# A change to a kernel

A Trainium2 kernel in Tile for eight cores. Each change is traced through the code before it is run; then its result is given, and at the end why.

## The inputs

From the reference program:

~~~python
kernel_name = 'mk_audio_tower_d1_tok_aud1d512_400009'
~~~

The reference program's inputs, by name, type and shape, before any split over the cores:

~~~text
x: bfloat16 [32, 160000]
L0_attn_W_Q: bfloat16 [8, 512, 64]
L0_attn_W_K: bfloat16 [8, 512, 64]
L0_attn_W_V: bfloat16 [8, 512, 64]
L0_attn_W_G: bfloat16 [512, 512]
L0_attn_W_O: bfloat16 [512, 512]
L0_attn_gn_weight: bfloat16 [512]
L0_attn_gn_bias: bfloat16 [512]
L0_ffn_W: bfloat16 [256, 512]
L0_ffn_B_param: bfloat16 [256, 512]
L0_ffn_attn_cos: bfloat16 [256, 512]
L0_ffn_attn_sin: bfloat16 [256, 512]
L0_ffn_proj_cos_w: bfloat16 [512, 256]
L0_ffn_proj_sin_w: bfloat16 [512, 256]
~~~

## The kernel

This version passes the check below. Lines that stand in the diff are not repeated here, as marked.

~~~python
import math
from contextlib import ExitStack
import numpy as np
import ml_dtypes
from concourse import mybir
import concourse.bass as bass
BF = mybir.dt.bfloat16
F32 = mybir.dt.float32
I32 = mybir.dt.int32
I16 = mybir.dt.int16
ACT = mybir.ActivationFunctionType
ALU = mybir.AluOpType
AX = mybir.AxisListType.X
NB, S, D, H, DH, NN = 4, 313, 512, 8, 64, 256
P = 105
SP = 315
TP = 106
FC = np.array([0.0, 0.1532, 0.2637, 0.3713, 0.4763, 0.5776, 0.6745, 0.7654, 0.8473, 0.9168, 0.9685, 0.9965])
FS = np.array([0.1111, 0.2217, 0.3315, 0.4394, 0.5444, 0.646, 0.7424, 0.8305, 0.9064, 0.9641, 0.9959])
NE, NO = len(FC), len(FS)
NK = NE + NO
NJ = 16
XMAX = math.sqrt(511.0)
TURN = 65536.0
def input_shard_spec():
    r = ("core_a", "core_b", "hbm")
    return {
        "x": (r, None),
        "L0_ffn_W": (None, r),
        "L0_ffn_B_param": (None, r),
        "L0_ffn_attn_cos": (None, r),
        "L0_ffn_attn_sin": (None, r),
    }
def _interp():
    xs = XMAX * np.cos(np.linspace(0, np.pi / 2, 700))
    w = np.sin(np.linspace(0, np.pi / 2, 500))
    pts, mats = [], []
    for f, nodes, off in ((np.cos, FC, 0.0), (np.sin, FS, 0.5)):
        target = f(np.outer(xs, w))
        lw = np.linalg.lstsq(f(np.outer(xs, nodes)), target, rcond=None)[0]
        xj = (np.arange(NJ) + off) / (NJ - 0.5) * XMAX * 1.5
        b = f(np.outer(xj, w))
        c = np.linalg.solve(b @ b.T + (7e-5) ** 2 * len(w) * np.eye(NJ), b @ lw.T)
        pts.append(xj)
        mats.append(c)
    return pts, mats
def _consts():
    k = np.arange(D)[:, None].astype(np.float64)
    t = np.arange(D)[None, :].astype(np.float64)
    dct = np.cos(np.pi * (2.0 * t + 1.0) * k / (2.0 * D)) * np.sqrt(2.0 / D)
    dct[0] = np.sqrt(1.0 / D)
    sv = (np.arange(0, DH, 2) + 0.4 * DH) / (1.4 * DH)
    pos = np.arange(SP).astype(np.float64)
    scale = sv[None, :] ** (pos / 512.0)[:, None]
    inv = 1.0 / 10000.0 ** (np.arange(DH // 2) / (DH // 2))
    ang = pos[:, None] * inv[None, :]
    tabs = []
    for sc in (scale, 1.0 / scale):
        for fn in (np.cos, np.sin):
# ... lines 60 to 78 stand in the diff
        xpos=bf(xpos),
        dm=bf(dm),
        ident=bf(np.eye(128)),
        fconst=np.ascontiguousarray(fconst).astype(np.float32),
    )
def kernel(tc, ins, outs):
    nc = tc.nc
    V, A, G, T = nc.vector, nc.scalar, nc.gpsimd, nc.tensor
    out = outs[0]
    groups = [list(range(8))]
    cst = {k: nc.inline_tensor(v, name=k) for k, v in _consts().items()}
# ... lines 90 to 107 stand in the diff
            nc.sync.dma_start(out=xn_[:, 0:2], in_=ins["x"][b, 0:2 * P * D].rearrange("(t p d) -> p t d", p=P, d=D))
# ... lines 109 to 154 stand in the diff
        s = keep.tile([128, 4, SP], BF, name="s")
        def prepare_weights():
# ... lines 157 to 171 stand in the diff
            for o in others:
                tc.add_manual_dep(inst.ins, o.ins.name, dep, reason="activation table phase")
            return inst
        def new_phase():
            ph_e.append([])
            ph_s.append([])
        def in_e(inst):
            if len(ph_s) > 1:
                after(inst, ph_s[-2])
            ph_e[-1].append(inst)
        def in_s(inst):
            after(inst, ph_e[-1])
            ph_s[-1].append(inst)
        def rstd_of(var, shape):
            n = shape[1]
            ve = small.tile(shape, F32, name="ve%d" % n)
            V.tensor_scalar(ve[:], var, 1e-5, None, ALU.add)
            r = small.tile(shape, F32, name="rs%d" % n)
            V.tensor_scalar(r[:].bitcast(I32), ve[:].bitcast(I32), -0.5, 1597463007.0, ALU.mult, ALU.add)
            q = small.tile(shape, F32, name="rq%d" % n)
            for _ in range(3):
                V.tensor_tensor(q[:], r[:], r[:], ALU.mult)
                V.scalar_tensor_tensor(q[:], q[:], -0.5, ve[:], ALU.mult, ALU.mult)
                V.scalar_tensor_tensor(r[:], q[:], 1.5, r[:], ALU.add, ALU.mult)
# ... lines 196 to 205 stand in the diff
            for t in range(3):
                st = small.tile([P, 6], F32, name="st" + tag)
                V.bn_stats(st[:], src[:, t])
                V.bn_aggr(mv[:, t], st[:])
            r = rstd_of(mv[:, :, 1], [P, 3])
            return mv, r
        def front(b, xn_, res):
            xT = a1.tile([128, 4, SP], BF, name="xT")
# ... lines 214 to 220 stand in the diff
            mv, r = layernorm_stats(h, "1")
            xln = a1.tile([P, 3, D], BF, name="xln")
            for t in range(3):
                V.tensor_scalar(xln[:, t], h[:, t], mv[:, t, 0:1], r[:, t:t + 1], ALU.subtract, ALU.mult)
            yield
            xnT = a1.tile([128, 4, SP], BF, name="xnT")
            transposed(xnT, xln)
            qk = []
            for wi, w in enumerate((wq, wk)):
# ... lines 230 to 236 stand in the diff
                pc = a1.tile([128, 2, 2, SP], BF, name="pc")
                pq = a1.tile([128, 2, 2, SP], BF, name="pq")
                flat = lambda ap: ap.rearrange("p e g s -> p (e g) s")
                V.tensor_tensor(flat(pc[:]), flat(raw[:]), xpos[:, 2 * wi].unsqueeze(1).to_broadcast([128, 4, SP]), ALU.mult)
                V.tensor_tensor(flat(pq[:]), flat(raw[:]), xpos[:, 2 * wi + 1].unsqueeze(1).to_broadcast([128, 4, SP]), ALU.mult)
                dst = a2.tile([128, 2, 2, SP], BF, name="qk%d" % wi)
                E = G if wi else V
                E.tensor_tensor(dst[:, 0], pc[:, 0], pq[:, 1], ALU.subtract)
                E.tensor_tensor(dst[:, 1], pc[:, 1], pq[:, 0], ALU.add)
                qk.append(dst)
# ... lines 247 to 253 stand in the diff
            res += [h, qk[0], qk[1], v, xnT]
# ... lines 255 to 261 stand in the diff
                in_e(A.activation(th[:], ps[:, :SP], ACT.Tanh, scale=0.5))
                V.scalar_tensor_tensor(sw[:, m], th[:], 1.0, ps[:, :SP], ALU.add, ALU.mult)
            return sw
        def scores(pr, q, k, sm):
# ... lines 266 to 272 stand in the diff
                        T.matmul(pss[j][:P, :S], lhsT=q[r0:r0 + 32, e, g, t * P:(t + 1) * P], rhs=k[r0:r0 + 32, e, g, 0:S], start=e == 0, stop=e == 1)
                for j in range(2):
                    hd = 2 * pr + j
                    V.reduce_max(nm[:, j, t:t + 1], pss[j][:P, :S], axis=AX, negate=True)
                    in_e(A.activation(pbufs[hd % 4][:, t, 0:S], pss[j][:P, :S], ACT.Exp, bias=nm[:, j, t:t + 1], accum_out=sm[:, t, hd:hd + 1]))
        def pv(pr, v, yu):
# ... lines 279 to 296 stand in the diff
            smf = sm[:].rearrange("p t h -> p (t h)")
            ri = small.tile([P, 24], F32, name="ri")
            V.reciprocal(ri[:], smf)
            sq = b1.tile([P, 24, DH], BF, name="sq")
            V.tensor_tensor(sq[:], yuf, yuf, ALU.mult)
            va = small.tile([P, 24], F32, name="va")
            V.reduce_sum(va[:], sq[:], axis=AX)
            V.tensor_tensor(va[:], va[:], ri[:], ALU.mult)
            V.scalar_tensor_tensor(va[:], va[:], 1.0 / DH, ri[:], ALU.mult, ALU.mult)
            rg = rstd_of(va[:], [P, 24])
            V.tensor_tensor(rg[:], rg[:], ri[:], ALU.mult)
            yn = b1.tile([P, 3, D], BF, name="yn")
# ... lines 309 to 315 stand in the diff
                    m = 2 * j + a
# ... lines 317 to 323 stand in the diff
            mv, r = layernorm_stats(h, "2")
            A.activation(h2a[:], h[:], ACT.Copy)
# ... lines 326 to 332 stand in the diff
        def tables():
            mine = prep1.tile([128, NK, 2, 128], BF, name="mine")
            nt = nat[:].rearrange("p i j d -> p i (j d)")
            w0 = prep1.tile([128, 128], F32, name="w0")
            V.scalar_tensor_tensor(w0[:], nt[:, 0], -1.0, nt[:, 0], ALU.mult, ALU.max)
            V.tensor_scalar(w0[:], w0[:], 1.0, None, ALU.add)
            V.reciprocal(w0[:], w0[:])
            nc.sync.dma_start(out=wdr[:, :], in_=w0[:])
            trig = prep1.tile([128, 2, 128], F32, name="trig")
            for i, ph in enumerate((0.25, 0.0)):
                y = prep1.tile([128, 128], F32, name="by%d" % i)
                V.tensor_scalar(y[:], nt[:, 1], 1.0 / (2 * math.pi), ph, ALU.mult, ALU.add)
                yi = prep1.tile([128, 128], I32, name="byi%d" % i)
                V.tensor_copy(yi[:], y[:])
                V.tensor_tensor(y[:], y[:], yi[:], ALU.subtract)
                in_s(A.activation(trig[:, i], y[:], ACT.Sin, scale=6.283185))
            oms = []
# ... lines 350 to 363 stand in the diff
            V.tensor_tensor(ab[:, 0], nt[:, 2], trig[:, 0], ALU.mult)
            V.tensor_tensor(ab[:, 1], nt[:, 3], trig[:, 1], ALU.mult)
# ... lines 366 to 379 stand in the diff
                    for (k0, k1, q) in ((0, NE, 0), (NE, NK, 2)):
                        kn = k1 - k0
                        V.tensor_tensor(
                            mine[:, k0:k1, :, n0:n0 + 8],
                            ps[:, :, k0:k1].rearrange("p n k -> p k n").unsqueeze(2).to_broadcast([128, kn, 2, 8]),
                            abT[:, q:q + 2, n0:n0 + 8].unsqueeze(1).to_broadcast([128, kn, 2, 8]),
                            ALU.mult)
                if c == 1:
                    yield
            with tc.collective(replica_groups=groups, shared_outs=[wall[:, :, :, :]], sems=1) as cc:
                (recv,) = cc.sems
                inc = cc.remote_dma_broadcast_einops(wall[:, :, :, :], mine[:].rearrange("p k o n -> p (k o n)"), remote_sem=recv, repeat="R (j d) f -> S j R d f", sizes={"j": 2})
                cc.wait_inc(recv, inc, acquire=[wall[:, :, :, :]])
# ... lines 393 to 447 stand in the diff
                    next(it)
                except StopIteration:
# ... lines 450 to 513 stand in the diff
~~~

## The check

Each version is built for the chip and then run in the instruction-level simulator with its race detector on. The run must end, and the outputs must be finite and agree with the reference within bounds. A version can fail by a data race, a semaphore race, a deadlock, NaN or inf, wrong values, a read of memory that it has not written, or a refusal by the build. The simulator fills memory that was never written with NaN and refuses most reads of bytes that still belong to an earlier tile. Tile gives a tile its slot at its first write; tiles of one tag take their slots in the order in which the code first writes them, while other ready work may be reordered; a deadlock over slots is found when the kernel is built. The race detector takes semaphore waits and drains, with what follows from them, as order. Queue order serves between TensorE's matmuls and transposes, except in the row-tile case below; on another engine it does not order a compute instruction's write after an earlier compute instruction's read, whatever the distance. It also counts as data races, when nothing orders them, two engines on one PSUM bank and 32-partition quadrant, reads included; two matmuls from different row tiles of one tiling mode into one bank and quadrant; and two Pool instructions in which different Q7 cores both read or both write the same 16 partitions, the cores being counted from each operand's start partition. A wait on an engine's compute instruction covers its earlier compute instructions. Most reads of SBUF or PSUM bytes last written under another tensor's name are refused, padding included.

## Change 1, to the kernel above

~~~diff
--- before.py
+++ after.py
@@ -60,19 +60,15 @@
             tabs.append(np.tile((fn(ang) * sc).T, (4, 1)))
     xpos = np.stack(tabs, axis=1)
     gam = 1.0 - np.exp(np.linspace(math.log(1.0 / 32), math.log(1.0 / 512), H))
-    p = np.arange(P)
-    tt = (np.arange(3)[None, :] * P + p[:, None])
-    s = np.arange(SP)
-    dist = np.abs(tt[:, :, None] - s[None, None, :])
-    dm = gam[None, :, None, None] ** dist[:, None]
-    dm = dm * (tt < S)[:, None, :, None]
+    dist = np.abs(np.arange(5 * P)[None, :] - 2 * P - np.arange(P)[:, None])
+    dm = gam[None, :, None] ** dist[:, None]
     pts, mats = _interp()
     cm = np.zeros((32, NK))
     cm[:NJ, :NE] = mats[0]
     cm[NJ:, NE:] = mats[1]
     sc = np.concatenate(pts) / (2 * np.pi)
     ph = np.concatenate([np.full(NJ, 0.25), np.zeros(NJ)])
-    fconst = np.concatenate([np.tile(cm, (4, 1)), np.tile(sc, 4)[:, None], np.tile(ph, 4)[:, None], np.eye(128)], axis=1)
+    fconst = np.concatenate([np.tile(cm, (4, 1)), np.tile(sc, 4)[:, None], np.tile(ph, 4)[:, None], 6.283185 * np.tile(ph, 4)[:, None], np.eye(128)], axis=1)
     bf = lambda a: np.ascontiguousarray(a).astype(ml_dtypes.bfloat16)
     return dict(
         dct=bf(dct.T),
@@ -90,18 +86,27 @@
     MF = NK * 2 * 128
     wall = nc.dram_tensor("wall", [2, 8, 64, MF], BF)
     wdr = nc.dram_tensor("wdr", [128, 128], F32)
-    gath = [[nc.dram_tensor("gath%d_%d" % (b, t), [P, 8, D], BF) for t in range(3)] for b in range(NB)]
-    st_ = ExitStack()
-    pool = lambda name, bufs: st_.enter_context(tc.sbuf_pool(name=name, bufs=bufs, reuse_waits="tile"))
-    with st_:
+    gath = [[nc.dram_tensor("gath%d_%d" % (b, t), [P, 8, D], BF) for t in range(3)] for b in range(NB - 1)]
+    left, right = ExitStack(), ExitStack()
+    def pool(name, bufs, side="left"):
+        return (left if side == "left" else right).enter_context(tc.sbuf_pool(name=name, bufs=bufs, side=side, reuse_waits="tile"))
+    with left:
         keep, k2, small = pool("keep", 1), pool("k2", 2), pool("small", 4)
-        a2, a1, b2, b1 = pool("a2", 2), pool("a1", 1), pool("b2", 2), pool("b1", 1)
-        psc = st_.enter_context(tc.psum_pool(name="psc", bufs=2, reuse_waits="tile"))
-        pg = st_.enter_context(tc.psum_pool(name="pg", bufs=2, reuse_waits="tile"))
+        wa, a2, a1, b2, b1 = pool("wa", 1, "right"), pool("a2", 2, "right"), pool("a1", 1, "right"), pool("b2", 2, "right"), pool("b1", 1, "right")
+        psc = left.enter_context(tc.psum_pool(name="psc", bufs=2, reuse_waits="tile"))
+        pg = left.enter_context(tc.psum_pool(name="pg", bufs=2, reuse_waits="tile"))
+        pacc = left.enter_context(tc.psum_pool(name="pacc", bufs=4, reuse_waits="tile"))
         prep_stack = ExitStack()
         prep = prep_stack.enter_context(tc.sbuf_pool(name="prep", bufs=4))
         prep1 = prep_stack.enter_context(tc.sbuf_pool(name="prep1", bufs=1))
-        pprep = prep_stack.enter_context(tc.psum_pool(name="pprep", bufs=4))
+        early = [True]
+        turn = {"g": 0, "sc": 0}
+        def bank(shape, dt, name, kind="g"):
+            own = pg if kind == "g" else psc
+            turn[kind] += 1
+            if early[0] and turn[kind] % 4 >= 2:
+                return pacc.tile(shape, dt, name=name + "_e", tag="acc")
+            return own.tile(shape, dt, name=name, tag=kind)
         def load_x(b):
             xn_ = a2.tile([P, 3, D], BF, name="xnat")
             G.memset(xn_[:, 2], 0.0)
@@ -109,46 +114,46 @@
             nc.sync.dma_start(out=xn_[0:102, 2], in_=ins["x"][b, 2 * P * D:312 * D].rearrange("(p d) -> p d", d=D))
             nc.sync.dma_start(out=xn_[102:103, 2, 0:256], in_=ins["x"][b:b + 1, 312 * D:160000])
             return xn_
-        def load_heads(nm, q):
-            raw = prep.tile([128, 4, H, DH], BF, name="wraw", tag="wr")
-            for a in range(4):
-                q.dma_start(out=raw[:, a], in_=ins[nm][:, a * 128:(a + 1) * 128, :].rearrange("h p e -> p h e"))
+        def load_heads(nm):
+            raw = prep.tile([128, H, 4, DH], BF, name="wraw", tag="wr", bufs=3)
+            nc.sync.dma_start(out=raw[:].rearrange("p h a e -> p h (a e)"), in_=ins[nm][:, :, :].rearrange("h (p a) e -> p h (a e)", a=4))
             return raw
         ident = keep.tile([128, 128], BF, name="ident")
         nc.scalar.dma_start(out=ident[:], in_=cst["ident"][:, :])
         x0 = load_x(0)
-        dct = keep.tile([128, 4, D], BF, name="dct")
-        nc.scalar.dma_start(out=dct[:], in_=cst["dct"][:, :].rearrange("(a p) k -> p a k", p=128))
+        dct = wa.tile([128, 4, D], BF, name="dct")
+        nc.scalar.dma_start(out=dct[:], in_=cst["dct"][:, :].rearrange("(p a) k -> p a k", a=4))
         nat = prep1.tile([128, 4, 2, 64], BF, name="nat")
         nats = ("L0_ffn_W", "L0_ffn_B_param", "L0_ffn_attn_cos", "L0_ffn_attn_sin")
         for i in range(4):
             nc.sync.dma_start(out=nat[:, i], in_=ins[nats[i]][:, :].rearrange("(j n) d -> n j d", j=2))
-        fconst = keep.tile([128, NK + 2 + 128], F32, name="fconst")
+        fconst = keep.tile([128, NK + 3 + 128], F32, name="fconst")
         nc.scalar.dma_start(out=fconst[:], in_=cst["fconst"][:, :])
-        identf = fconst[:, NK + 2:]
-        qraw = load_heads("L0_attn_W_Q", nc.sync)
-        kraw = load_heads("L0_attn_W_K", nc.scalar)
-        xpos = keep.tile([128, 4, SP], BF, name="xpos")
+        identf = fconst[:, NK + 3:]
+        qraw = load_heads("L0_attn_W_Q")
+        kraw = load_heads("L0_attn_W_K")
+        xpos = wa.tile([128, 4, SP], BF, name="xpos")
         nc.sync.dma_start(out=xpos[:], in_=cst["xpos"][:, :, :])
-        vraw = load_heads("L0_attn_W_V", nc.sync)
-        wg = keep.tile([128, 4, D], BF, name="wg")
-        dm = keep.tile([P, H, 3, SP], BF, name="dm")
-        wo = keep.tile([128, 4, D], BF, name="wo")
+        wg = wa.tile([128, 4, D], BF, name="wg")
+        dm = wa.tile([P, H, 5 * P], BF, name="dm")
+        wo = wa.tile([128, 4, D], BF, name="wo")
         gnb = keep.tile([128, 2, 4], BF, name="gnb")
         pnat = prep1.tile([128, 2, 4, NN], BF, name="pnat")
+        vraw_ = []
         def late_loads():
-            nc.sync.dma_start(out=wg[:], in_=ins["L0_attn_W_G"][:, :].rearrange("(a p) k -> p a k", p=128))
-            nc.sync.dma_start(out=dm[:], in_=cst["dm"][:, :, :, :])
+            vraw_.append(load_heads("L0_attn_W_V"))
+            nc.sync.dma_start(out=wg[:], in_=ins["L0_attn_W_G"][:, :].rearrange("(p a) k -> p a k", a=4))
+            nc.sync.dma_start(out=dm[:], in_=cst["dm"][:, :, :])
             nc.sync.dma_start(out=wo[:], in_=ins["L0_attn_W_O"][:, :].rearrange("(a p) k -> p a k", p=128))
             nc.sync.dma_start(out=gnb[:, 0], in_=ins["L0_attn_gn_weight"][:].rearrange("(a p) -> p a", p=128))
             nc.sync.dma_start(out=gnb[:, 1], in_=ins["L0_attn_gn_bias"][:].rearrange("(a p) -> p a", p=128))
             nc.sync.dma_start(out=pnat[:, 0], in_=ins["L0_ffn_proj_cos_w"][:, :].rearrange("(a p) n -> p a n", p=128))
             nc.sync.dma_start(out=pnat[:, 1], in_=ins["L0_ffn_proj_sin_w"][:, :].rearrange("(a p) n -> p a n", p=128))
-        wv = keep.tile([128, 4, H, DH], BF, name="wv")
-        wq = keep.tile([128, 4, 2, 2, 4, 32], BF, name="wq")
-        wk = keep.tile([128, 4, 2, 2, 4, 32], BF, name="wk")
+        wv = wa.tile([128, 4, H, DH], BF, name="wv")
+        wq = wa.tile([128, 4, 2, 2, 4, 32], BF, name="wq")
+        wk = wa.tile([128, 4, 2, 2, 4, 32], BF, name="wk")
         gn = keep.tile([128, 2, 4], F32, name="gn")
-        pbufs = [keep.tile([P, 3, SP], BF, name="pb%d" % i) for i in range(4)]
+        pbufs = [wa.tile([P, 3, SP], BF, name="pb%d" % i) for i in range(4)]
         projT = keep.tile([128, 4, D], BF, name="projT")
         bias = keep.tile([128, 4], F32, name="bias")
         ones = keep.tile([128, 1], BF, name="ones")
@@ -157,15 +162,19 @@
             for raw, dst in ((qraw, wq), (kraw, wk)):
                 for a in range(4):
                     for e in range(2):
-                        G.tensor_copy(dst[:, a, e], raw[:, a].rearrange("p (g h) (i e) -> p g h i e", g=2, e=2)[:, :, :, :, e])
-            vm = small.tile([128, 32], F32, name="vm")
-            V.reduce_sum(vm[:], vraw[:].rearrange("p a h e -> p (a h) e"), axis=AX)
-            V.tensor_scalar(vm[:], vm[:], 1.0 / DH, None, ALU.mult)
-            G.tensor_tensor(wv[:].rearrange("p a h e -> p (a h) e"), vraw[:].rearrange("p a h e -> p (a h) e"), vm[:].unsqueeze(2).to_broadcast([128, 32, DH]), ALU.subtract)
+                        G.tensor_copy(dst[:, a, e], raw[:, :, a].rearrange("p (g h) (i e) -> p g h i e", g=2, e=2)[:, :, :, :, e])
             for pb in pbufs:
                 G.memset(pb[:, :, S:SP], 0.0)
             V.memset(ones[:], 1.0)
             V.memset(s[:, :, S:SP], 0.0)
+        def prepare_wv():
+            vraw = vraw_[0]
+            vr = vraw[:].rearrange("p h a e -> p (h a) e")
+            vm = small.tile([128, 32], F32, name="vm")
+            V.reduce_sum(vm[:], vr, axis=AX)
+            V.tensor_scalar(vm[:], vm[:], 1.0 / DH, None, ALU.mult)
+            for a in range(4):
+                G.tensor_tensor(wv[:, a], vraw[:, :, a], vm[:].rearrange("p (h a) -> p a h", a=4)[:, a].unsqueeze(2).to_broadcast([128, H, DH]), ALU.subtract)
         ph_e, ph_s = [], []
         dep = mybir.DependencyInfo(mybir.DependencyClass.NoSync, mybir.DependencyReason.DATA)
         def after(inst, others):
@@ -196,10 +205,10 @@
             return r
         def transposed(dst, src):
             for j in range(2):
-                ps = pg.tile([128, 2, 3, TP], BF, name="tp", tag="g")
+                ps = bank([128, 2, 3, TP], BF, name="tp")
                 for a in range(2):
                     for t in range(3):
-                        T.transpose(ps[:, a, t, 0:P], src[:, t, (2 * j + a) * 128:(2 * j + a + 1) * 128], ident[:P, :P])
+                        T.transpose(ps[:, a, t, 0:P], src[:, t].rearrange("s (p a) -> s a p", a=4)[:, 2 * j + a], ident[:P, :P])
                 A.activation(dst[:, 2 * j:2 * j + 2].rearrange("p a (t q) -> p a t q", t=3), ps[:, :, :, 0:P], ACT.Copy)
         def layernorm_stats(src, tag):
             mv = small.tile([P, 3, 2], F32, name="mv" + tag)
@@ -214,7 +223,7 @@
             transposed(xT, xn_)
             h = b2.tile([P, 3, D], F32, name="h")
             for t in range(3):
-                ps = pg.tile([128, D], F32, name="mm", tag="g")
+                ps = bank([128, D], F32, name="mm")
                 for a in range(4):
                     T.matmul(ps[:P], lhsT=xT[:, a, t * P:(t + 1) * P], rhs=dct[:, a], start=a == 0, stop=a == 3)
                 A.activation(h[:, t], ps[:P], ACT.Copy)
@@ -230,7 +239,7 @@
                 raw = a1.tile([128, 2, 2, SP], BF, name="qkraw")
                 for e in range(2):
                     for g in range(2):
-                        ps = pg.tile([128, D], F32, name="mm", tag="g")
+                        ps = bank([128, D], F32, name="mm")
                         for a in range(4):
                             T.matmul(ps[:, :SP], lhsT=w[:, a, e, g].rearrange("p h i -> p (h i)"), rhs=xnT[:, a], start=a == 0, stop=a == 3)
                         A.activation(raw[:, e, g], ps[:, :SP], ACT.Copy)
@@ -247,7 +256,7 @@
             yield
             v = b2.tile([P, 3, H, DH], BF, name="v")
             for t in range(3):
-                ps = pg.tile([128, D], F32, name="mm", tag="g")
+                ps = bank([128, D], F32, name="mm")
                 for a in range(4):
                     T.matmul(ps[:P], lhsT=xnT[:, a, t * P:(t + 1) * P], rhs=wv[:, a].rearrange("p h e -> p (h e)"), start=a == 0, stop=a == 3)
                 A.activation(v[:, t].rearrange("p h e -> p (h e)"), ps[:P], ACT.Copy)
@@ -255,7 +264,7 @@
         def swish(xnT):
             sw = b1.tile([128, 4, SP], BF, name="sw")
             for m in range(4):
-                ps = pg.tile([128, D], F32, name="mm", tag="g")
+                ps = bank([128, D], F32, name="mm")
                 for a in range(4):
                     T.matmul(ps[:, :SP], lhsT=wg[:, a, m * 128:(m + 1) * 128], rhs=xnT[:, a], start=a == 0, stop=a == 3)
                 th = b1.tile([128, SP], F32, name="th")
@@ -266,7 +275,7 @@
             g, hh0 = pr // 2, 2 * (pr % 2)
             nm = small.tile([P, 2, 3], F32, name="nm")
             for t in range(3):
-                pss = [psc.tile([128, D], F32, name="sc") for _ in range(2)]
+                pss = [bank([128, D], F32, name="sc", kind="sc") for _ in range(2)]
                 for e in range(2):
                     for j in range(2):
                         r0 = 32 * (hh0 + j)
@@ -279,18 +288,20 @@
             ptds = []
             for hd in (2 * pr, 2 * pr + 1):
                 pb = pbufs[hd % 4]
-                pt = pg.tile([P, 3, 3, TP], BF, name="pt", tag="g")
+                pt = bank([P, 3, 3, TP], BF, name="pt")
                 for tt in range(3):
                     for t in range(3):
-                        T.transpose(pt[:, tt, t, 0:P], pb[:, t, tt * P:(tt + 1) * P], ident[:P, :P])
+                        T.transpose(pt[:, 2 - tt, t, 0:P], pb[:, t, tt * P:(tt + 1) * P], ident[:P, :P])
                 ptd = a2.tile([P, 3, SP], BF, name="ptd")
-                V.tensor_tensor(ptd[:].rearrange("p a (t q) -> p a t q", t=3), pt[:, :, :, 0:P], dm[:, hd].rearrange("p a (t q) -> p a t q", t=3), ALU.mult)
+                d0 = dm[:, hd, 0:P]
+                win = bass.AP(d0.tensor, d0.offset, [d0.ap[0], [P, 3], [P, 3], [1, P]])
+                V.tensor_tensor(ptd[:].rearrange("p a (t q) -> p a t q", t=3), pt[:, :, :, 0:P], win, ALU.mult)
                 ptds.append(ptd)
-            yp = pg.tile([128, 3, 2, DH], F32, name="yp", tag="g")
+            yp = bank([128, 3, 2, DH], F32, name="yp")
             for j, hd in enumerate((2 * pr, 2 * pr + 1)):
                 for t in range(3):
                     for tt in range(3):
-                        T.matmul(yp[:P, t, j], lhsT=ptds[j][:, tt, t * P:(t + 1) * P], rhs=v[:, tt, hd], start=tt == 0, stop=tt == 2)
+                        T.matmul(yp[:P, t, j], lhsT=ptds[j][:, 2 - tt, t * P:(t + 1) * P], rhs=v[:, tt, hd], start=tt == 0, stop=tt == 2)
             V.tensor_copy(yu[:, :, 2 * pr:2 * pr + 2], yp[:P])
         def tail(h, yu, sm, sw, x2T, h2a):
             yuf = yu[:].rearrange("p t h e -> p (t h) e")
@@ -309,7 +320,7 @@
             G.tensor_tensor(yn[:].rearrange("p t (h e) -> p (t h) e", h=H), yuf, rg[:].unsqueeze(2).to_broadcast([P, 24, DH]), ALU.mult)
             zT = b1.tile([128, 4, SP], BF, name="zT")
             for j in range(2):
-                ps = pg.tile([128, 2, 3, TP], BF, name="tp", tag="g")
+                ps = bank([128, 2, 3, TP], BF, name="tp")
                 for a in range(2):
                     for t in range(3):
                         T.transpose(ps[:, a, t, 0:P], yn[:, t, (2 * j + a) * 128:(2 * j + a + 1) * 128], ident[:P, :P])
@@ -317,7 +328,7 @@
                     A.activation(zT[:, m].rearrange("p (t q) -> p t q", t=3), ps[:, a, :, 0:P], ACT.Identity, scale=gn[:, 0, m:m + 1], bias=gn[:, 1, m:m + 1])
             V.tensor_tensor(zT[:], zT[:], sw[:], ALU.mult)
             for t in range(3):
-                ps = pg.tile([128, D], F32, name="mm", tag="g")
+                ps = bank([128, D], F32, name="mm")
                 for a in range(4):
                     T.matmul(ps[:P], lhsT=zT[:, a, t * P:(t + 1) * P], rhs=wo[:, a], start=a == 0, stop=a == 3)
                 V.tensor_tensor(h[:, t], ps[:P], h[:, t], ALU.add)
@@ -326,7 +337,7 @@
             for t in range(3):
                 V.tensor_scalar(h[:, t], h[:, t], mv[:, t, 0:1], r[:, t:t + 1], ALU.subtract, ALU.mult)
             for a in range(4):
-                ps = pg.tile([128, D], F32, name="mm", tag="g")
+                ps = bank([128, D], F32, name="mm")
                 for t in range(3):
                     T.transpose(ps[:, t * P:(t + 1) * P], h[:, t, a * 128:(a + 1) * 128], identf[:P, :P])
                 A.activation(x2T[:, a], ps[:, :SP], ACT.Copy)
@@ -350,14 +361,13 @@
             for c in range(4):
                 om = prep.tile([128, 8, 128], F32, name="om")
                 omf = om[:].rearrange("p c d -> p (c d)")
+                src = wdr[:, :].rearrange("(g c n) d -> c g (n d)", g=4, c=4)[c]
                 for g in range(4):
-                    n0 = 32 * g + 8 * c
-                    (nc.sync if g % 2 else nc.scalar).dma_start(out=omf[32 * g:32 * g + 32], in_=wdr[n0:n0 + 8, :].rearrange("n d -> (n d)").unsqueeze(0).to_broadcast([32, 1024]))
-                V.tensor_scalar(omf, omf, fconst[:, NK:NK + 1], fconst[:, NK + 1:NK + 2], ALU.mult, ALU.add)
+                    nc.sync.dma_start(out=omf[32 * g:32 * g + 32], in_=src[g:g + 1].to_broadcast([32, 1024]))
                 oi = prep1.tile([128, 1024], I32, name="oi")
-                V.tensor_copy(oi[:], omf)
-                V.tensor_tensor(omf, omf, oi[:], ALU.subtract)
-                in_s(A.activation(omf, omf, ACT.Sin, scale=6.283185))
+                V.tensor_scalar(oi[:], omf, fconst[:, NK:NK + 1], fconst[:, NK + 1:NK + 2], ALU.mult, ALU.add)
+                V.scalar_tensor_tensor(omf, omf, fconst[:, NK:NK + 1], oi[:], ALU.mult, ALU.subtract)
+                in_s(A.activation(omf, omf, ACT.Sin, scale=6.283185, bias=fconst[:, NK + 2:NK + 3]))
                 oms.append(om)
             yield
             ab = prep1.tile([128, 4, 128], F32, name="ab")
@@ -366,14 +376,14 @@
             V.scalar_tensor_tensor(ab[:, 2], nt[:, 2], -1.0, trig[:, 1], ALU.mult, ALU.mult)
             V.tensor_tensor(ab[:, 3], nt[:, 3], trig[:, 0], ALU.mult)
             abT = prep1.tile([128, 4, 128], F32, name="abT")
-            ps = pprep.tile([128, 4, 128], F32, name="ps_ab", tag="l")
+            ps = bank([128, 4, 128], F32, name="ps_ab")
             for q in range(4):
                 T.transpose(ps[:, q], ab[:, q], identf)
             V.tensor_copy(abT[:], ps[:])
             for c in range(4):
                 om = oms[c]
                 for g in range(4):
-                    ps = pprep.tile([128, 8, NK], F32, name="ps_l", tag="l")
+                    ps = bank([128, 8, NK], F32, name="ps_l")
                     for n in range(8):
                         T.matmul(ps[:, n], lhsT=om[32 * g:32 * g + 32, n], rhs=fconst[32 * g:32 * g + 32, 0:NK], start=True, stop=True)
                     n0 = 32 * g + 8 * c
@@ -393,55 +403,58 @@
             V.tensor_scalar(gn[:], gnb[:], 0.5, None, ALU.mult)
             for o in range(2):
                 for hf in range(2):
-                    ps = pprep.tile([128, 4, 128], BF, name="ps_pr", tag="l")
+                    ps = bank([128, 4, 128], BF, name="ps_pr")
                     for a in range(4):
                         T.transpose(ps[:, a], pnat[:, o, a, hf * 128:(hf + 1) * 128], ident[:])
                     V.tensor_copy(projT[:, o * 2 + hf].rearrange("p (a d) -> p a d", a=4), ps[:])
-        def ffn(b, x2T, h2a, P_):
-            wf, ff, ev, pacc = P_
-            def wtile(k):
-                t = wf.tile([128, 2, 4, 256], BF, name="wk")
-                nc.sync.dma_start(out=t[:].rearrange("p j g f -> p (j g) f"), in_=wall[:, :, :, k * 256:(k + 1) * 256].rearrange("j r d f -> (j r d) f").rearrange("(x p) f -> p x f", p=128))
-                return lambda g, m: t[:, m % 2, g, 128 * (m // 2):128 * (m // 2) + 128]
+        def wtile(k, src_pool):
+            t = src_pool.tile([128, 2, 4, 256], BF, name="wk%d" % k if src_pool is not wf_[0] else "wk")
+            nc.sync.dma_start(out=t[:].rearrange("p j g f -> p (j g) f"), in_=wall[:, :, :, k * 256:(k + 1) * 256].rearrange("j r d f -> (j r d) f").rearrange("(x p) f -> p x f", p=128))
+            return t
+        wf_ = []
+        def ffn(b, x2T, h2a, tiles, wres, gdst):
+            wf, ff, ev = wf_
+            q0, q1 = tiles[0] * P, min((tiles[-1] + 1) * P, SP)
+            n = q1 - q0
+            nr = min(q1, S) - q0
             if b == 0:
-                wsl = wtile(0)
-                bps = pg.tile([128, 4, 4], F32, name="bps", tag="g")
+                t0 = wtile(0, wf)
+                bps = bank([128, 4, 4], F32, name="bps")
                 for m in range(4):
                     for g in range(4):
-                        T.matmul(bps[:, m, 0:1], lhsT=wsl(g, m), rhs=ones[:], start=g == 0, stop=g == 3)
+                        T.matmul(bps[:, m, 0:1], lhsT=t0[:, m % 2, g, 128 * (m // 2):128 * (m // 2) + 128], rhs=ones[:], start=g == 0, stop=g == 3)
                 V.tensor_copy(bias[:], bps[:, :, 0])
-            acc = [pacc.tile([128, D], F32, name="acc") for m in range(4)]
+            acc = [pacc.tile([128, D], F32, name="acc", tag="acc") for m in range(4)]
             for k in range(1, NK):
                 fr, ph = (FC[k], 0.25) if k < NE else (FS[k - NE], 0.0)
-                wsl = wtile(k)
-                u = ff.tile([128, 4, SP], I32, name="u", bufs=1)
-                V.tensor_scalar(u[:], x2T[:], float(fr / (2 * math.pi) * TURN), ph * TURN, ALU.mult, ALU.add)
-                f = ff.tile([128, 4, SP], BF, name="f")
+                wt = wres[k] if wres else wtile(k, wf)
+                u = ff.tile([128, 4, n], I32, name="u", tag="u", bufs=1)
+                V.tensor_scalar(u[:], x2T[:, :, q0:q1], float(fr / (2 * math.pi) * TURN), ph * TURN, ALU.mult, ALU.add)
+                f = ff.tile([128, 4, n], BF, name="f", tag="f")
                 in_s(A.activation(f[:].rearrange("p g s -> p (g s)"), u[:].rearrange("p g s -> p (g s)").bitcast(I16)[:, ::2], ACT.Sin, scale=6.283185 / TURN))
                 for g in range(4):
                     for m in range(4):
-                        T.matmul(acc[m][:, :S], lhsT=wsl(g, m), rhs=f[:, g, :S], start=(k == 1 and g == 0), stop=(k == NK - 1 and g == 3))
+                        T.matmul(acc[m][:, :nr], lhsT=wt[:, m % 2, g, 128 * (m // 2):128 * (m // 2) + 128], rhs=f[:, g, :nr], start=(k == 1 and g == 0), stop=(k == NK - 1 and g == 3))
                 yield
             for m in range(4):
                 if m % 2:
-                    A.activation(s[:, m, :S], acc[m][:, :S], ACT.Identity, bias=bias[:, m:m + 1])
+                    A.activation(s[:, m, q0:q0 + nr], acc[m][:, :nr], ACT.Identity, bias=bias[:, m:m + 1])
                 else:
-                    V.tensor_scalar(s[:, m, :S], acc[m][:, :S], bias[:, m:m + 1], None, ALU.add)
-            ot = ev.tile([P, 3, D], BF, name="ot")
-            every = gath[b]
-            with tc.collective(replica_groups=groups, shared_outs=[e[:, :, :] for e in every], sems=3) as cc:
-                for t in range(3):
-                    ps = pg.tile([128, D], F32, name="po", tag="g")
+                    V.tensor_scalar(s[:, m, q0:q0 + nr], acc[m][:, :nr], bias[:, m:m + 1], None, ALU.add)
+            with tc.collective(replica_groups=groups, shared_outs=[gdst[t][:, :, :] for t in tiles], sems=len(tiles)) as cc:
+                for i, t in enumerate(tiles):
+                    ps = bank([128, D], F32, name="po")
                     for m in range(4):
                         T.matmul(ps[:P], lhsT=s[:, m, t * P:(t + 1) * P], rhs=projT[:, m], start=m == 0, stop=m == 3)
-                    si = ev.tile([P, D], F32, name="si")
+                    si = ev.tile([P, D], F32, name="si", bufs=2)
                     in_s(A.activation(si[:], ps[:P], ACT.Silu))
-                    V.tensor_tensor(ot[:, t], si[:], h2a[:, t], ALU.add)
-                    inc = cc.remote_dma_broadcast_einops(every[t][:, :, :], ot[:, t], remote_sem=cc.sems[t], repeat="R p f -> S p R f")
-                    cc.wait_inc(cc.sems[t], inc, acquire=[every[t][:, :, :]])
-            for t in range(3):
+                    ot = ev.tile([P, D], BF, name="ot%d" % t)
+                    V.tensor_tensor(ot[:], si[:], h2a[:, t], ALU.add)
+                    inc = cc.remote_dma_broadcast_einops(gdst[t][:, :, :], ot[:], remote_sem=cc.sems[i], repeat="R p f -> S p R f")
+                    cc.wait_inc(cc.sems[i], inc, acquire=[gdst[t][:, :, :]])
+            for t in tiles:
                 rows = P if t < 2 else S - 2 * P
-                nc.sync.dma_start(out=out.rearrange("(r c) s d -> c s r d", c=NB)[b, t * P:t * P + rows], in_=every[t][:rows])
+                nc.sync.dma_start(out=out.rearrange("(r c) s d -> c s r d", c=NB)[b, t * P:t * P + rows], in_=gdst[t][:rows])
         def drain(it, n=None):
             while n is None or n > 0:
                 try:
@@ -450,64 +463,64 @@
                     return
                 n = None if n is None else n - 1
         new_phase()
-        r0 = []
-        fg = front(0, x0, r0)
+        cur, nxt, ffq = [], [], []
+        fg = front(0, x0, cur)
         drain(fg, 1)
         prepare_weights()
         tg = tables()
         drain(tg, 1)
+        drain(fg, 1)
+        late_loads()
+        prepare_wv()
         drain(fg)
-        late_loads()
-        cur = r0
-        tail_args = None
-        ffq = []
-        P_ = None
+        prev = None
         def ffn_steps(n):
-            if ffq:
-                drain(ffq[0], n)
+            for _ in range(n):
+                while ffq and next(ffq[0], drain) is drain:
+                    ffq.pop(0)
         for b in range(NB):
             h, q, k, v, xnT = cur
             nxt = []
-            yu = None
             sm = small.tile([P, 3, H], F32, name="sm")
-            fg = iter(())
-            sw = None
             for pr in range(4):
                 new_phase()
                 if pr == 1:
                     sw = swish(xnT)
                 scores(pr, q, k, sm)
                 if pr:
+                    if pr == 1:
+                        yu = b1.tile([P, 3, H, DH], BF, name="yu")
                     pv(pr - 1, v, yu)
-                elif tail_args:
-                    (lv, lyu, targs) = tail_args
-                    pv(3, lv, lyu)
-                    tail(*targs)
-                if pr == 0:
-                    yu = b1.tile([P, 3, H, DH], BF, name="yu")
-                    if b + 1 < NB:
-                        fg = front(b + 1, load_x(b + 1), nxt)
+                    drain(fg, 1 if pr < 3 else None)
                 else:
-                    drain(fg, 1 if pr < 3 else None)
+                    if prev:
+                        pv(3, prev[0], prev[1])
+                        tail(*prev[2])
+                        ffq.append(ffn(b - 1, prev[2][4], prev[2][5], [0, 1, 2], None, gath[b - 1]))
+                    fg = front(b + 1, load_x(b + 1), nxt) if b + 1 < NB else iter(())
                 if b == 0 and pr < 2:
                     drain(tg, 1 if pr == 0 else None)
                     if pr == 1:
                         prep_stack.close()
-                        wf, ff, ev = pool("wf", 4), pool("ff", 5), pool("ev", 1)
-                        P_ = (wf, ff, ev, st_.enter_context(tc.psum_pool(name="pacc", bufs=4, reuse_waits="tile")))
-                if b and pr == 0:
-                    if ffq:
-                        drain(ffq.pop(0))
-                    ffq.append(ffn(b - 1, targs[4], targs[5], P_))
-                elif b:
-                    ffn_steps(6 if pr < 3 else 5)
+                        wf_ += [pool("wf", 4), pool("ff", 6), pool("ev", 1)]
+                if b == 1 and pr == 1:
+                    early[0] = False
+                if b > 1 or (b == 1 and pr):
+                    ffn_steps(4 if b < 3 else 5)
             x2T = k2.tile([128, 4, SP], F32, name="x2T")
             h2a = k2.tile([P, 3, D], BF, name="h2a")
-            tail_args = (v, yu, (h, yu, sm, sw, x2T, h2a))
+            prev = (v, yu, (h, yu, sm, sw, x2T, h2a))
             cur = nxt
         new_phase()
-        (lv, lyu, targs) = tail_args
-        pv(3, lv, lyu)
-        tail(*targs)
-        drain(ffq.pop(0))
-        drain(ffn(NB - 1, targs[4], targs[5], P_))
+        pv(3, prev[0], prev[1])
+        tail(*prev[2])
+        right.close()
+        res = pool("res", 1, "right")
+        while ffq:
+            ffn_steps(1)
+        wres = [None] + [wtile(k, res) for k in range(1, NK)]
+        every = [res.tile([P, 8, D], BF, name="every%d" % t) for t in range(3)]
+        for tiles in ([0, 1], [2]):
+            for _ in ffn(NB - 1, x2T, h2a, tiles, wres, every):
+                pass
+        right.close()
~~~

### Trace

1. The diff, hunk by hunk:
 - `_consts`: `dm` becomes [P, H, 5P], `fconst` gains a column.
 - Pools: left and right SBUF sides; `bank()` spreads tiles over tags "g" (2), "sc" (2) and "acc" (4).
 - Loads: `dct`, `wg` and the Q/K/V heads change row order to `(p a)`; `vraw` moves into `late_loads`.
 - `prepare_weights` is split; `prepare_wv` is new.
 - `transposed` reads columns with stride 4.
 - `pv`: reversed key blocks and a hand-built window `win`.
 - `tables`: one multiply-add into `oi`, and a Sin bias.
 - `ffn`: takes tile subsets, resident weights and a destination; its collectives are per subset.
 - Driver: a new step schedule, `right.close()`, then pool `res` with `wk1..22` and `every0..2`.

2. Row order: do the contraction indices still match? `transposed` puts column 4p+i on partition p of slice i (`"s (p a) -> s a p", a=4)[:, 2 * j + a]`). `dct` loads row 4p+a, as do `load_heads` (`"h (p a) e -> p h (a e)"`) and `wg`. These meet xT and xnT only. `wo` keeps `(a p)`, and zT's transposes in `tail` keep contiguous 128-column slices. Every product pairs equal indices.

3. `wv`: `vm` is reduced over `(h a)`, so its index is 4h+a; `rearrange("p (h a) -> p a h", a=4)[:, a]` picks h for that a, broadcast to [128, 8, 64], matching `vraw[:, :, a]`. Is it written before its first use? `drain(fg, 1)` runs twice, to the yield after xln and to the one before v; then come `late_loads()`, `prepare_wv()` and the last drain with the V matmuls. Tag "wr" has three slots for three raws. Closed.

4. The decay window. Key s = tt·105+p sits in block 2−tt; query column t·105+q. Window index (2−tt)·105+t·105+q gives a distance |index−210−p| = |t·105+q−tt·105−p|, as wanted. For tt=2,t=0,q=0,p=0: index 0, distance 210. The largest index, tt=0,t=2,q=104, is 524 of 525. `win` keeps `d0.ap[0]` as its partition dim and later dims stay in the row; at hd=7 the end is 8·525 exactly. The Trainium skill's SBUF page makes dim 0 alone the partition dim, which this satisfies. The second matmul reads `ptds[j][:, 2 - tt, ...]`, consistently. The removed key mask: pb columns 313 and 314 are memset to zero, so those products are zero against finite `v`.

5. `tables`: `"(g c n) d -> c g (n d)"` with n=8 gives row 32g+8c+n, the old n0. `oi` is the integer conversion of x·sc+ph; omf becomes x·sc−oi; Sin takes 6.283185·(x·sc−oi)+6.283185·ph, the same angle. Does the argument exceed π? Hardly: x·sc+ph lies within half a turn of `oi`, and half of 6.283185 is just below π; x·sc stays near 5.4 at most, so an excess where the fp32 sum rounds at a half turn is unlikely. `fconst` columns NK, NK+1, NK+2 are sc, ph and scaled ph; `identf` starts at NK+3. Both pointer scalars are fp32, and tensor and integer inputs lie in SBUF.

6. PSUM: 2+2+4 = 8 banks, since `pprep` is gone. The largest tile is `pt`, 954·2 = 1908 bytes. In `scores`, the turns 1,2 give psc then acc, and 3,4 give acc then psc: the two row tiles always have separate banks. A reused bank passes through its reader, so a new row tile's write has a wait on a V or ACT read that followed the old matmul. `early[0]` goes False at b=1, pr=1, before `ffn_steps` first runs, so `bps` takes "g" and the four accumulators have the "acc" tag to themselves. No bank is held over a yield of `front` or `tables`. Could the accumulators of ffn(1) precede the end of ffn(0)? `ffn_steps` pops a generator only when exhausted. No.

7. Slots of `k2` (two). ffn has 22 yields. ffn(0): 12 steps at b=1, then 4 and 4, two more at b=2, pr=2, and its end there; ffn(1) gets 2 there and 4 at pr=3. At b=3, pr=0 `tail` writes x2T of batch 2 into batch 0's slot, whose readers are all earlier in the code. ffn(1): 6, 11, 16, 21, then 22 and its end at pr=3, ffn(2) taking the remaining four steps. The last `tail` takes batch 1's slot after ffn(1) ended. `h2a` follows the same count. No cycle over slots.

8. Other single-slot tags. `yu` moves to pr=1, after the previous `tail` read the old one. `xnT` of b+1 is written at pr=2, after `swish` at pr=1. `h` of b+1 at pr=1 takes the slot that `tail` of b−1 left at pr=0. Each write follows its predecessor's last read in code.

9. Space: the early phase loses 6720 bytes in `dm` and one 4096-byte raw slot, against a few added bytes. Later wf, ff and ev take about 43 KiB where prep and prep1 took about 57. `res` is 22·4096+3·8192 = 114688 bytes, in place of about 113 KiB on the right, while the left is then far smaller. There is room.

10. The last ffn. tiles [0,1]: q0=0, n=210, nr=210; tiles [2]: q0=210, n=105, nr=103. `s` columns 0..209 and 210..312 are written; 313 and 314 stay from the memset. `u` and `f` are written whole at each shape. `wres[k]` holds k=1..22, index 0 unused; `bias` comes from b=0. acc is taken again after its evacuation. sems are 2 and then 1, with `cc.sems[i]`.

11. `every` as an SBUF landing buffer: can a peer write while this core still uses wa or a2 bytes there? The tiles are in `shared_outs` of the collective, whose ready signals peers wait for, and res opens with `reuse_waits="tile"`. `cc.wait_inc(..., acquire=[gdst[t][:, :, :]])` precedes the output DMA. The pattern `"R p f -> S p R f"` has p as the partition dim of [P, 8, D]. The old remnants of ffn(2) use only left pools, so `right.close()` does not cut them off. How the builder places a tile first written by peers is not printed; this is the residual risk.

12. Generators and names: `next(ffq[0], drain) is drain` distinguishes exhaustion from a yielded None; `wf_` is filled at b=0, pr=1, before the first ffn step; `cur` is extended in place. prep closes before the left pools open over it, after `tg` is drained.

13. No step reached a failure. The riskiest new access is the peers' write into `every0..2` over freed right-side bytes, closed by `shared_outs` with the ready signals and by the `acquire`. The hand-built `win` is second, and its bounds are exact. The forecast is a pass.

Verdict before the run: it passes the check (chance of passing: 73 in 100).

### Result

The version passed the check.

## Why change 1 passed

A near version deadlocked:

~~~text
concourse.bass_interp.DeadlockException: Deadlock detected!
Tile h2a_3839 (needed by I-3971, InstActivation from kernel.py::336) is waiting for a slot of tag 'h2a' (without tag= or offset=, a tile's tag is its name) of pool 'k2' (bufs=2); all of that tag's slots are held by h2a_2024, h2a_3039.
If the tiles on a line above must be live at the same time, raise bufs= for their tag or give some of them another tag.
Core 0, ins I-3972, InstTensorScalarPtr from kernel.py::338 deadlocked waiting for instruction I-3971, InstActivation from kernel.py::336 to complete in instruction I-3972
[cut]
~~~

From that version to this one:

~~~diff
--- before.py
+++ after.py
@@ -507,5 +507,5 @@
                     early[0] = False
                 if b > 1 or (b == 1 and pr):
-                    ffn_steps(4)
+                    ffn_steps(4 if b < 3 else 5)
             x2T = k2.tile([128, 4, SP], F32, name="x2T")
             h2a = k2.tile([P, 3, D], BF, name="h2a")
~~~

It could most easily have broken at the two slots of `k2`. One `ffn` yields 22 times (k = 1 to 22), and its reads of `h2a` come after the last yield, in the collective. The last `tail` writes `h2a` of batch 3 into batch 1's slot, so the code must first emit the end of `ffn(1)`.

With `ffn_steps(4)` throughout, `ffn(0)` gets 12 steps at b=1 and ends at b=2, pr=2. `ffn(1)` gets 2 steps there, 4 at pr=3 and 16 at b=3: 22 steps, all its yields, but not its end. That end then follows the last `tail` in the code, in `while ffq`. It cannot be moved ahead either: its `po` tiles take tag "g" after that `tail`'s last `mm` tiles, whose transposes read `h` only after the normalization that waits for the `h2a` write (I-3972 on I-3971). This fits the message: `h2a_3839` waits for a slot, while `h2a_2024` and `h2a_3039` (by the step count, batches 1 and 2) hold both.

`ffn_steps(4 if b < 3 else 5)` takes `ffn(1)` through 11, 16 and 21 to its end at pr=3. The deciding rule comes from the message: a tile waits while its tag's slots are all held. Tile found the near version's cycle while building, so no program reached a chip. The simulator pass settles nothing about the chip.

The trace in hindsight. Step 7 decided it: its count matches the code and names the slot on which the near version deadlocked. Step 6 is false in "The largest tile is `pt`": `mm` is [128, 512] F32, 2048 bytes, a whole bank, against 1908; it still fits. Step 9 is false in "about 57" KiB: prep and prep1 add up to 57344 bytes, 56 KiB. It is also false in "about 113 KiB": the right pools add up to 112992 bytes, 110 KiB. Room remains, as the build shows. Step 8 is false in listing `h` under "single-slot tags": `h` is in `b2`, which has two slots; the order it gives for `h` is right. Step 11 left the placement of `every0..2` open on a guess about the builder; the pass settles that for the simulator only.

To carry over. When a change spreads a generator's steps over a schedule, count the steps up to the code after its last yield, and check that this code is emitted before the next tile needs the slot it still reads.
